# A change to a kernel

A Trainium2 kernel in Tile for eight cores. Each change is traced through the code before it is run; then its result is given, and at the end why.

## The inputs

From the reference program:

~~~python
kernel_name = 'mk_perceiver_d1_seqx_r2_0ef1a9'
~~~

The reference program's inputs, by name, type and shape, before any split over the cores:

~~~text
x: bfloat16 [1, 512, 512]
ctx_1024: bfloat16 [1, 8192, 512]
L0_xattn_Wq: bfloat16 [512, 512]
L0_xattn_bq: bfloat16 [512]
L0_xattn_Wk: bfloat16 [512, 512]
L0_xattn_bk: bfloat16 [512]
L0_xattn_Wv: bfloat16 [512, 512]
L0_xattn_bv: bfloat16 [512]
L0_xattn_We: bfloat16 [512, 512]
L0_xattn_be: bfloat16 [512]
L0_attn_W_qkva: bfloat16 [1536, 512]
L0_attn_gamma: bfloat16 [512]
L0_ffn_gate_w: bfloat16 [16, 512]
L0_ffn_w1: bfloat16 [16, 512, 512]
L0_ffn_w2: bfloat16 [16, 512, 512]
L0_ffn_shared_gu: bfloat16 [1024, 512]
L0_ffn_shared_down: bfloat16 [512, 512]
~~~

## The kernel

This version passes the check below.

~~~python
import concourse.bass as bass
import concourse.tile as tile
from concourse import mybir
BF = mybir.dt.bfloat16
F32 = mybir.dt.float32
I32 = mybir.dt.int32
ACT = mybir.ActivationFunctionType
ALU = mybir.AluOpType
AX = mybir.AxisListType
GROUPS = [list(range(8))]
SCALE = 1.0 / (32.0 ** 0.5)
LN_EPS = 1e-5
BIG = 1e26
MAGIC = float(0x5F3759DF)
TINY = LN_EPS * 1e-24 / 512.0
def input_shard_spec():
    every = ("core_a", "core_b", "hbm")
    return {
        "ctx_1024": (None, every, None),
        "L0_ffn_w1": (every, None, None),
        "L0_ffn_w2": (every, None, None),
    }
def kernel(tc, ins, outs):
    nc = tc.nc
    out = outs[0]
    pid = nc.partition_id()
    with tc.sbuf_pool(name="sb", bufs=1) as sb, \
            tc.psum_pool(name="ps", bufs=1, reuse_waits="tile") as psp, \
            tc.sbuf_pool(name="pp", bufs=6) as pp, \
            tc.manual_schedule():
        kept = {}
        def T(shape, dt, name):
            key = (name, *shape)
            if key not in kept:
                kept[key] = sb.tile(shape, dt, name=name)
            return kept[key]
        names = [0]
        def bank(b, shape=(128, 512)):
            names[0] += 1
            return psp.tile(list(shape), F32, name=f"b{names[0]}", offset=b * 2048)
        ring = [7]
        turn = [0]
        def ps_tile():
            turn[0] += 1
            return bank(ring[turn[0] % len(ring)])
        x = ins["x"][0]
        ctx = ins["ctx_1024"][0]
        xt = [T([128, 2, 512], BF, f"xt{c}") for c in range(2)]
        ctxT = [T([128, 4, 512], BF, f"ctxT{h}") for h in range(2)]
        wq = T([128, 4, 512], BF, "wq")
        wk = T([128, 4, 512], BF, "wk")
        wv = T([128, 4, 512], BF, "wv")
        we = T([128, 4, 512], BF, "we")
        w1T = [T([128, 4, 512], BF, f"w1T{e}") for e in range(2)]
        w2T = [T([128, 4, 512], BF, f"w2T{e}") for e in range(2)]
        wqg = T([128, 4, 1536], BF, "wqkvaT")
        guT = T([128, 4, 1024], BF, "guT")
        dnT = T([128, 4, 512], BF, "dnT")
        gwT = T([128, 4, 16], BF, "gwT")
        def wslice(key, lo, hi):
            return ins[key][:, lo:hi].rearrange("(k p) e -> p k e", p=128)
        def xload(c):
            nc.sync.dma_start(out=xt[c][:], in_=x[c * 256:(c + 1) * 256, :].rearrange("(q p) d -> p q d", p=128))
        xload(0)
        xload(1)
        nc.scalar.dma_start(out=wk[:, :, 0:128], in_=wslice("L0_xattn_Wk", 0, 128))
        nc.sync.dma_start_transpose(out=ctxT[0][:], in_=ctx[0:512, :])
        nc.scalar.dma_start(out=wv[:, :, 0:128], in_=wslice("L0_xattn_Wv", 0, 128))
        nc.scalar.preload_act_table_set("natural_log_exp_and_others")
        nc.sync.dma_start(out=wq[:, :, 0:128], in_=wslice("L0_xattn_Wq", 0, 128))
        nc.sync.dma_start_transpose(out=ctxT[1][:], in_=ctx[512:1024, :])
        for w, key in ((wq, "L0_xattn_Wq"), (wk, "L0_xattn_Wk"), (wv, "L0_xattn_Wv")):
            nc.sync.dma_start(out=w[:, :, 128:512], in_=wslice(key, 128, 512))
        nc.sync.dma_start(out=we[:], in_=wslice("L0_xattn_We", 0, 512))
        nc.sync.dma_start_transpose(out=wqg[:], in_=ins["L0_attn_W_qkva"][:, :])
        nc.sync.dma_start_transpose(out=gwT[:], in_=ins["L0_ffn_gate_w"][:, :])
        nc.sync.dma_start_transpose(out=guT[:], in_=ins["L0_ffn_shared_gu"][:, :])
        for e in range(2):
            nc.sync.dma_start_transpose(out=w1T[e][:], in_=ins["L0_ffn_w1"][e])
        nc.sync.dma_start_transpose(out=dnT[:], in_=ins["L0_ffn_shared_down"][:, :])
        for e in range(2):
            nc.sync.dma_start_transpose(out=w2T[e][:], in_=ins["L0_ffn_w2"][e])
        identb = T([128, 128], BF, "identb")
        nc.gpsimd.memset(identb[:], 1.0)
        nc.gpsimd.affine_select(out=identb[:], in_=identb[:], pattern=[[-1, 128]], compare_op=ALU.is_equal,
                                fill=0.0, base=0, channel_multiplier=1)
        braw = T([16, 128], BF, "braw")
        for i, key in enumerate(("L0_xattn_bq", "L0_xattn_be", "L0_attn_gamma", "L0_xattn_bv")):
            nc.gpsimd.dma_start(out=braw[4 * i:4 * i + 4, :], in_=ins[key][:].rearrange("(k p) -> k p", p=128))
        bcol = T([128, 16], F32, "bcol")
        bq, be, gam = (bcol[:, 4 * i:4 * i + 4] for i in range(3))
        bvh = T([128, 4], BF, "bvh")
        be2 = T([128, 4], F32, "be2")
        ones = T([128, 128], BF, "ones")
        nc.vector.memset(ones[:], 1.0 / 512.0)
        kT = T([128, 4, 1024], BF, "kT")
        qT = T([128, 4, 2, 256], BF, "qT")
        vaug = T([128, 8, 16, 33], BF, "vaug")
        nc.vector.memset(vaug[:, :, :, 32:33], 1.0)
        carry = [T([128, 4, 17], F32, f"carry{c}") for c in range(2)]
        nc.vector.memset(carry[0][:], 0.0)
        sel2 = T([128, 2, 32], BF, "sel2")
        nc.gpsimd.memset(sel2[:], 0.0)
        sel = sel2[:, 0, 0:16]
        own = T([128, 16], BF, "own")
        nc.gpsimd.tensor_copy(own[:], identb[:, bass.ds(pid * 16, 16)])
        def make_sel():
            self32 = T([128, 16], F32, "self32")
            nc.vector.tensor_reduce(out=self32[:], in_=identb[:].rearrange("p (r a) -> p a r", a=16), axis=AX.X, op=ALU.add)
            nc.vector.tensor_copy(sel, self32[:])
            nc.vector.tensor_copy(sel2[:, 1, 16:32], self32[:])
        epsb = T([128, 1], F32, "epsb")
        nc.vector.memset(epsb[:], LN_EPS)
        def warm(n, t):
            for i in range(n):
                nc.tensor.matmul(t[:, 0:128], lhsT=ones[:], rhs=ones[:], start=True, stop=True)
        def bc(ap, n=4):
            return ap.unsqueeze(1).to_broadcast([128, n, ap.shape[-1]])
        def rsqrt(out_, v, n, tag, eng=nc.vector):
            t = T([128, n], F32, "nr" + tag)
            eng.tensor_scalar(out=out_.bitcast(I32), in0=v.bitcast(I32), scalar1=-0.5, scalar2=MAGIC,
                              op0=ALU.mult, op1=ALU.add)
            for _ in range(2):
                eng.tensor_tensor(out=t[:], in0=out_, in1=out_, op=ALU.mult)
                if eng is nc.vector:
                    eng.scalar_tensor_tensor(out=t[:], in0=t[:], scalar=-0.5, in1=v, op0=ALU.mult, op1=ALU.mult)
                    eng.scalar_tensor_tensor(out=out_, in0=t[:], scalar=1.5, in1=out_, op0=ALU.add, op1=ALU.mult)
                else:
                    eng.tensor_tensor(out=t[:], in0=t[:], in1=v, op=ALU.mult)
                    eng.tensor_scalar(out=t[:], in0=t[:], scalar1=-0.5, scalar2=1.5, op0=ALU.mult, op1=ALU.add)
                    eng.tensor_tensor(out=out_, in0=out_, in1=t[:], op=ALU.mult)
        def biases(t):
            nc.tensor.matmul(t[:, 0:16], lhsT=braw[:], rhs=identb[0:16, 0:16], start=True, stop=True)
            nc.vector.tensor_copy(bcol[:], t[:, 0:16])
            nc.vector.tensor_copy(bvh[:], bcol[:, 12:16])
        xn0 = [T([128, 2, 512], BF, f"xn0_{c}") for c in range(2)]
        xc = [T([128, 4, 256], BF, f"xc{c}") for c in range(2)]
        mv = [T([128, 2, 2], F32, f"mv{c}") for c in range(2)]
        rstd = [T([128, 2], F32, f"rstd{c}") for c in range(2)]
        def x_stats(c, q):
            st = T([128, 2, 6], F32, f"bn{c}")
            nc.vector.bn_stats(out=st[:, q, :], in_=xt[c][:, q, :])
            nc.vector.bn_aggr(out=mv[c][:, q, :], in_=st[:, q, :])
        def x_rstd(c):
            nc.scalar.activation(rstd[c][:], mv[c][:, :, 1], ACT.Ln, bias=epsb[:])
            nc.scalar.activation(rstd[c][:], rstd[c][:], ACT.Exp, scale=-0.5)
        def x_norm(c):
            for q in range(2):
                nc.vector.tensor_scalar(out=xn0[c][:, q, :], in0=xt[c][:, q, :], scalar1=mv[c][:, q, 0:1],
                                        scalar2=rstd[c][:, q:q + 1], op0=ALU.subtract, op1=ALU.mult)
        def x_turn(c, half, t, eng="dve"):
            for i in range(2):
                m = 2 * half + i
                for q in range(2):
                    nc.tensor.matmul(t[:, i * 256 + q * 128:i * 256 + (q + 1) * 128], lhsT=xn0[c][:, q, m * 128:(m + 1) * 128],
                                     rhs=identb[:], start=(i == 0 and q == 0), stop=(i == 1 and q == 1))
            dst = xc[c][:, 2 * half:2 * half + 2, :].rearrange("p m t -> p (m t)")
            if eng == "act":
                nc.scalar.activation(dst, t, ACT.Identity)
            else:
                nc.vector.tensor_copy(dst, t)
        def q_proj(pairs, t):
            for i, (c, g) in enumerate(pairs):
                for k in range(4):
                    nc.tensor.matmul(t[:, i * 256:(i + 1) * 256], lhsT=wq[:, k, g * 128:(g + 1) * 128], rhs=xc[c][:, k, :],
                                     start=(i == 0 and k == 0), stop=(i == len(pairs) - 1 and k == 3))
            for i, (c, g) in enumerate(pairs):
                nc.vector.tensor_scalar(out=qT[:, g, c, :], in0=t[:, i * 256:(i + 1) * 256], scalar1=bq[:, g:g + 1], scalar2=None,
                                        op0=ALU.add)
        def k_proj(g, h, t, eng="dve"):
            for k in range(4):
                nc.tensor.matmul(t, lhsT=wk[:, k, g * 128:(g + 1) * 128], rhs=ctxT[h][:, k, :], start=(k == 0), stop=(k == 3))
            dst = kT[:, g, h * 512:(h + 1) * 512]
            if eng == "act":
                nc.scalar.activation(dst, t, ACT.Identity)
            else:
                nc.vector.tensor_copy(dst, t)
        def v_proj(g, h, t):
            for i in range(4):
                for k in range(4):
                    nc.tensor.matmul(t[:, i * 128:(i + 1) * 128], lhsT=ctxT[h][:, k, i * 128:(i + 1) * 128],
                                     rhs=wv[:, k, g * 128:(g + 1) * 128], start=(i == 0 and k == 0), stop=(i == 3 and k == 3))
            nc.vector.tensor_copy(vaug[:, 4 * h:4 * h + 4, 4 * g:4 * g + 4, 0:32],
                                  t.rearrange("p (i h e) -> p i h e", i=4, h=4))
        r1 = [[T([128, 2, 2, 128], BF, f"r1_{c}_{g}") for g in range(4)] for c in range(2)]
        r2 = [T([128, 8, 16], F32, f"r2_{c}") for c in range(2)]
        r3 = [T([128, 8, 4, 32], BF, f"r3_{c}") for c in range(2)]
        rw = [T([128, 2, 16], F32, f"rw_{c}") for c in range(2)]
        r4 = [[T([128, 512], BF, f"r4_{c}_{q}") for q in range(2)] for c in range(2)]
        r5 = [[T([128, 512], BF, f"r5_{c}_{q}") for q in range(2)] for c in range(2)]
        every = [t for c in range(2) for t in (*r1[c], r2[c], r3[c], rw[c], *r4[c], *r5[c])]
        def scores(i, c, g, ktp, safe=False):
            ts = [bank(2 * ((2 * i + pr) % 3), (128, 2, 2, 256)) for pr in range(2)]
            for kt in range(2):
                for pr in range(2):
                    for hh in range(2):
                        j = 2 * pr + hh
                        ko = (2 * ktp + kt) * 128
                        nc.tensor.matmul(ts[pr][:, hh, kt, :], lhsT=kT[32 * j:32 * j + 32, g, ko:ko + 128],
                                         rhs=qT[32 * j:32 * j + 32, g, c, :], start=not safe or kt == 0, stop=not safe)
            if safe:
                for j in range(4):
                    for kt in range(2):
                        nc.tensor.matmul(ts[j // 2][:, j % 2, kt, :], lhsT=pick[32 * j:32 * j + 32, 4 * g + j, :],
                                         rhs=mT[c][32 * j:32 * j + 32, :],
                                         start=False, stop=kt == 1)
            ps = []
            for pr in range(2):
                p = pp.tile([128, 2, 2, 256], BF, name="P")
                nc.scalar.activation(p[:], ts[pr][:], ACT.Exp, scale=SCALE)
                ps.append(p)
            return ps
        def av(g, ktp, pr, p, acc):
            for kt in range(2):
                for hh in range(2):
                    j = 2 * pr + hh
                    for qc in range(2):
                        first = ktp == 0 and pr == 0 and kt == 0 and hh == 0 and qc == 0
                        last = ktp == 3 and pr == 1 and kt == 1 and hh == 1 and qc == 1
                        nc.tensor.matmul(acc[:, qc, j, :], lhsT=p[:, hh, kt, qc * 128:(qc + 1) * 128],
                                         rhs=vaug[:, 2 * ktp + kt, 4 * g + j, :], start=first, stop=last)
        def finish_group(c, g, acc, cc, sems):
            ob = T([128, 2, 2, 128], BF, f"ob{c}_{g}")
            dst = ob[:, :, 1, :].rearrange("p q (h e) -> p q h e", e=32)
            if g == 3:
                sb4 = T([128, 2, 4, 1], F32, f"sb4_{c}_{g}")
                nc.vector.tensor_copy(sb4[:], acc[:, :, :, 32:33])
            nc.vector.tensor_copy(ob[:, :, 0, :].rearrange("p q (h e) -> p q h e", e=32), acc[:, :, :, 0:32])
            if g == 3 and c == 1:
                nc.scalar.activation(dst, sb4[:].to_broadcast([128, 2, 4, 32]), ACT.Identity)
            elif g == 3:
                nc.vector.tensor_copy(dst, sb4[:].to_broadcast([128, 2, 4, 32]))
            else:
                sb4 = T([128, 2, 4, 1], BF, f"sb4_{c}_{g}")
                nc.vector.tensor_copy(sb4[:], acc[:, :, :, 32:33])
                nc.gpsimd.tensor_copy(dst, sb4[:].to_broadcast([128, 2, 4, 32]))
            inc = cc.remote_dma_broadcast_einops(
                r1[c][g][:].rearrange("p q v e -> p (q v e)"), ob[:].rearrange("p q v e -> p (q v e)"),
                remote_sem=sems[max(g - 2, 0)], rearrange="R (S a) f -> S (R a) f")
            if g == 3:
                cc.wait_inc(sems[1], inc, acquire=[r1[c][3][:]])
            elif g == 2:
                cc.wait_inc(sems[0], 3 * inc, acquire=[r1[c][i][:] for i in range(3)])
        an = [T([128, 4, 32], BF, f"an{c}") for c in range(2)]
        u = [T([128, 4, 32], F32, f"u{c}") for c in range(2)]
        X = [{}, {}]
        def merge(c, gs):
            n = len(gs)
            po = ps_tile()
            for i, g in enumerate(gs):
                r = r1[c][g]
                for v in range(2):
                    for q in range(2):
                        o = (v * n + i) * 32 + 16 * q
                        nc.tensor.matmul(po[:, o:o + 16], lhsT=r[:, q, v, :], rhs=sel,
                                         start=(i == 0 and q == 0 and v == 0), stop=(i == n - 1 and q == 1 and v == 1))
            w = n * 32
            rs = T([128, w], F32, f"rS{c}_{gs[0]}")
            sl = slice(gs[0], gs[-1] + 1)
            nc.vector.reciprocal(rs[:], po[:, w:2 * w])
            nc.vector.tensor_tensor(out=an[c][:, sl, :].rearrange("p g t -> p (g t)"), in0=po[:, 0:w], in1=rs[:], op=ALU.mult)
            nc.vector.tensor_tensor(out=u[c][:, sl, :].rearrange("p g t -> p (g t)"), in0=po[:, w:2 * w], in1=rs[:], op=ALU.max)
        xb = [T([128, 4, 2, 16], F32, f"xb{c}") for c in range(2)]
        xbc = [T([128, 4, 32], F32, f"xbc{c}") for c in range(2)]
        xbh = T([128, 4, 2, 32], BF, "xbh")
        wem = T([128, 4, 128], BF, "wem")
        def own_x(t):
            for m in range(4):
                for k in range(4):
                    nc.tensor.matmul(t[:, 256 + m:257 + m], lhsT=we[:, k, m * 128:(m + 1) * 128], rhs=bvh[:, k:k + 1],
                                     start=(m == 0 and k == 0), stop=False)
            for c in range(2):
                for m in range(4):
                    for q in range(2):
                        o = ((c * 4 + m) * 2 + q) * 16
                        nc.tensor.matmul(t[:, o:o + 16], lhsT=xt[c][:, q, m * 128:(m + 1) * 128], rhs=own[:],
                                         start=False, stop=(o == 240))
            nc.vector.tensor_tensor(out=be2[:], in0=t[:, 256:260], in1=be, op=ALU.add)
            for c in range(2):
                nc.vector.tensor_tensor(out=xb[c][:].rearrange("p m q a -> p m (q a)"),
                                        in0=t[:, c * 128:(c + 1) * 128].rearrange("p (m s) -> p m s", m=4),
                                        in1=be2[:].unsqueeze(2).to_broadcast([128, 4, 32]), op=ALU.add)
                nc.vector.tensor_copy(xbh[:, :, c, :], xb[c][:].rearrange("p m q a -> p m (q a)"))
        def centre_x(t):
            for m in range(4):
                nc.tensor.matmul(t[:, 0:64], lhsT=ones[:], rhs=xbh[:, m].rearrange("p c t -> p (c t)"), start=(m == 0), stop=(m == 3))
            for c in range(2):
                nc.vector.tensor_tensor(out=xbc[c][:], in0=xb[c][:].rearrange("p m q a -> p m (q a)"),
                                        in1=bc(t[:, c * 32:(c + 1) * 32]), op=ALU.subtract)
        def we_mean(g):
            s = T([128, 1], F32, f"wes{g}")
            nc.vector.tensor_reduce(out=s[:], in_=we[:, g, :], axis=AX.X, op=ALU.add)
            nc.vector.tensor_scalar(out=wem[:, g, :], in0=s[:].to_broadcast([128, 128]), scalar1=-1.0 / 512.0, scalar2=None,
                                    op0=ALU.mult)
        eps2 = {}
        for tag, val in (("a", TINY * 2.0 ** 42), ("f", LN_EPS)):
            eps2[tag] = T([128, 1], F32, "eps2" + tag)
            nc.vector.memset(eps2[tag][:], val)
        ln21 = T([128, 1], F32, "ln21")
        nc.vector.memset(ln21[:], 21.0 * 0.6931471805599453)
        def out_proj(c, gs, xp, first, last):
            for g in gs:
                for m in range(4):
                    wm = we[:, g, m * 128:(m + 1) * 128]
                    a = an[c][:, g, :]
                    nc.tensor.matmul(xp[:, m * 32:(m + 1) * 32], lhsT=wm, rhs=a, start=(first and g == gs[0] and m == 0), stop=False)
                    nc.tensor.matmul(xp[:, m * 32:(m + 1) * 32], lhsT=wem[:, g, :], rhs=a, start=False, stop=(last and m == 3 and g == gs[-1]))
        def out_plain(c, xq):
            for g in range(4):
                for m in range(4):
                    nc.tensor.matmul(xq[:, m * 32:(m + 1) * 32], lhsT=we[:, g, m * 128:(m + 1) * 128], rhs=an[c][:, g, :],
                                     start=(g == 0 and m == 0), stop=(g == 3 and m == 3))
        def v3(ap):
            return ap.rearrange("p (m t) -> p m t", m=4)
        def inv_std(c, tag, st):
            rs = T([128, 32], F32, f"rs{tag}{c}")
            if c == 0:
                v = T([128, 32], F32, f"v{tag}{c}")
                nc.vector.tensor_scalar(out=v[:], in0=st[:, 0:32], scalar1=0.0 if tag == "a" else LN_EPS, scalar2=TINY,
                                        op0=ALU.add, op1=ALU.max)
                rsqrt(rs[:], v[:], 32, f"{tag}{c}")
            else:
                up = 2.0 ** 42 if tag == "a" else 1.0
                nc.scalar.activation(rs[:], st[:, 0:32], ACT.Ln, scale=up, bias=eps2[tag][:])
                nc.scalar.activation(rs[:], rs[:], ACT.Exp, scale=-0.5, bias=ln21[:] if tag == "a" else 0.0)
            return rs
        def square_mean(c, tag, d):
            sq = T([128, 4, 32], BF, f"sq{tag}{c}")
            nc.vector.tensor_tensor(out=sq[:], in0=d[:], in1=d[:], op=ALU.mult)
            X[c]["sq" + tag] = sq
        def mean_mm(*srcs):
            st = ps_tile()
            for i in range(4 * len(srcs)):
                nc.tensor.matmul(st[:, 0:32], lhsT=ones[:], rhs=srcs[i // 4][:, i % 4], start=(i == 0), stop=(i == 4 * len(srcs) - 1))
            return st
        def s1_first(c, gs, t=None):
            X[c]["xp"] = ps_tile() if t is None else t
            out_proj(c, gs, X[c]["xp"], True, gs[-1] == 3)
        def s1_last(c):
            d = X[c]["d"] = T([128, 4, 32], F32, f"d{c}")
            nc.vector.tensor_tensor(out=d[:], in0=v3(X[c]["xp"][:, 0:128]), in1=xbc[c][:], op=ALU.add)
            square_mean(c, "a", d)
        def s2(c):
            d = X[c]["d"]
            st = mean_mm(X[c]["sqa"])
            rs = inv_std(c, "a", st)
            xn = X[c]["xn"] = T([128, 4, 32], BF, f"xn{c}")
            nc.vector.scalar_tensor_tensor(out=xn[:], in0=bc(rs[:]), scalar=TINY ** -0.5, in1=d[:], op0=ALU.min, op1=ALU.mult)
        def s2_x1(c):
            x1 = X[c]["x1"] = T([128, 4, 32], F32, f"x1_{c}")
            xq = ps_tile()
            out_plain(c, xq)
            nc.vector.tensor_tensor(out=x1[:], in0=v3(xq[:, 0:128]), in1=xb[c][:].rearrange("p m q a -> p m (q a)"), op=ALU.add)
        def s3(c, cc, sems):
            for _ in s3_parts(c, cc, sems):
                pass
        def s3_parts(c, cc, sems):
            xn = X[c]["xn"]
            if len(ring) > 2:
                ha, hv, hq = (ps_tile()[:, 0:128] for _ in range(3))
            else:
                hp = ps_tile()
                ha, hv, hq = (hp[:, i * 128:(i + 1) * 128] for i in range(3))
            for j, (h, e0) in enumerate(((ha, 8), (hv, 4), (hq, 0))):
                if j == 2 and c == 0:
                    yield
                for i in range(4):
                    for k in range(4):
                        lone = len(ring) > 2
                        nc.tensor.matmul(h[:, i * 32:(i + 1) * 32], lhsT=wqg[:, k, (e0 + i) * 128:(e0 + i + 1) * 128], rhs=xn[:, k, :],
                                         start=(i == 0 and k == 0 and (lone or j == 0)),
                                         stop=(i == 3 and k == 3 and (lone or j == 2)))
            tz = T([128, 4, 2, 16], F32, f"tz{c}")
            a, a0 = az[c], a0z[c]
            ypl = T([128, 2, 128], F32, f"ypl{c}")
            pl, yl = ypl[:, 0, :], ypl[:, 1, :]
            tv = tz[:].rearrange("p m q t -> p (m q) t")
            nc.scalar.activation(tz[:].rearrange("p m q t -> p (m q t)"), ha, ACT.Tanh, scale=0.5)
            nc.vector.tensor_scalar(out=a[:, :, 1:16], in0=tv[:, :, 1:16], scalar1=0.5, scalar2=0.5, op0=ALU.mult, op1=ALU.add)
            nc.vector.tensor_scalar(out=a0[:, :, 0:1], in0=tv[:, :, 0:1], scalar1=0.5, scalar2=0.5, op0=ALU.mult, op1=ALU.add)
            a2 = a[:].rearrange("p s t -> p (s t)")
            nc.vector.tensor_tensor_scan(out=yl, data0=a2, data1=hv,
                                         initial=0.0, op0=ALU.mult, op1=ALU.add)
            nc.vector.tensor_tensor_scan(out=pl, data0=a2, data1=a0[:].rearrange("p s t -> p (s t)"),
                                         initial=0.0, op0=ALU.mult, op1=ALU.add)
            cy = T([128, 16], F32, f"cy{c}")
            nc.vector.tensor_copy(cy[:], ypl[:].rearrange("p v (s t) -> p (v s) t", t=16)[:, :, 15])
            inc = cc.remote_dma_broadcast_einops(r2[c][:], cy[:], remote_sem=sems[2], repeat="R p f -> S p R f")
            cc.wait_inc(sems[2], inc, acquire=[r2[c][:]])
            X[c]["gate"] = pl, yl, hq
        def s3_tail(c):
            pl, yl, hq = X[c]["gate"]
            nc.vector.tensor_tensor(out=yl, in0=yl, in1=hq, op=ALU.mult)
            nc.vector.tensor_tensor(out=pl, in0=pl, in1=hq, op=ALU.mult)
            X[c]["pl"], X[c]["yl"] = pl, yl
        def s3_add(c):
            yl = X[c]["yl"]
            nc.vector.tensor_tensor(out=yl, in0=yl, in1=X[c]["x1"][:].rearrange("p m t -> p (m t)"), op=ALU.add)
            ylh = X[c]["ylh"] = T([128, 4, 32], BF, f"ylh{c}")
            nc.vector.tensor_copy(ylh[:], v3(yl))
            if c == 1:
                nc.vector.tensor_copy(yaz[1][:, :, 0], carry[0][:, :, 16])
        def s4(c):
            pa, ya = paz[c], yaz[c]
            rr = r2[c][:].rearrange("p r (v m q) -> p v m q r", v=2, m=4, q=2)
            nc.vector.tensor_copy(pa[:, :, 1:17].rearrange("p m (q r) -> p m q r", q=2), rr[:, 0])
            nc.vector.tensor_copy(ya[:, :, 1:17].rearrange("p m (q r) -> p m q r", q=2), rr[:, 1])
            nc.vector.tensor_tensor_scan(out=carry[c][:].rearrange("p m s -> p (m s)"),
                                         data0=pa[:].rearrange("p m s -> p (m s)"),
                                         data1=ya[:].rearrange("p m s -> p (m s)"),
                                         initial=0.0, op0=ALU.mult, op1=ALU.add)
            x2 = X[c]["x2"] = T([128, 4, 32], F32, f"x2_{c}")
            mine = carry[c][:, :, 0:16].rearrange("p m (q r) -> p m q r", q=2)[:, :, :, bass.ds(pid, 1)]
            x2h = X[c]["x2h"] = T([128, 4, 32], BF, f"x2h{c}")
            for dst in (x2h, x2):
                nc.vector.tensor_tensor(out=dst[:].rearrange("p m (q t) -> p m q t", q=2),
                                        in0=X[c]["pl"].rearrange("p (m q t) -> p m q t", m=4, q=2),
                                        in1=mine.to_broadcast([128, 4, 2, 16]), op=ALU.mult)
            nc.vector.tensor_tensor(out=x2[:], in0=x2[:], in1=v3(X[c]["yl"]), op=ALU.add)
        def s5(c, between=lambda: None):
            x2 = X[c]["x2"]
            mt = mean_mm(X[c]["ylh"], X[c]["x2h"])
            between()
            d3 = X[c]["d3"] = T([128, 4, 32], F32, f"d{c}")
            nc.vector.tensor_tensor(out=d3[:], in0=x2[:], in1=bc(mt[:, 0:32]), op=ALU.subtract)
            square_mean(c, "f", d3)
        def s6(c, cc, sems, between=lambda: None):
            d3 = X[c]["d3"]
            st = mean_mm(X[c]["sqf"])
            between()
            rs = inv_std(c, "f", st)
            xf = X[c]["xf"] = T([128, 4, 32], F32, f"xf{c}")
            xh = X[c]["xh"] = T([128, 4, 32], BF, f"xh{c}")
            nc.vector.tensor_tensor(out=xh[:], in0=d3[:], in1=bc(rs[:]), op=ALU.mult)
            inc = cc.remote_dma_broadcast_einops(r3[c][:].rearrange("p r m t -> p r (m t)"), xh[:].rearrange("p m t -> p (m t)"),
                                                 remote_sem=sems[3], repeat="R p f -> S p R f")
            cc.wait_inc(sems[3], inc, acquire=[r3[c][:]])
            nc.vector.tensor_tensor(out=xf[:], in0=d3[:], in1=bc(rs[:]), op=ALU.mult)
        def s7_router(c, t=None):
            xf = X[c]["xf"]
            lg = ps_tile() if t is None else t
            for k in range(4):
                nc.tensor.matmul(lg[0:32, 0:16], lhsT=xf[:, k, :], rhs=gwf[:, k, :], start=(k == 0), stop=(k == 3))
            t8 = T([32, 8], F32, f"t8{c}")
            lgs = T([32, 16], F32, f"lgs{c}")
            nc.vector.tensor_copy(lgs[:], lg[0:32, 0:16])
            nc.vector.max(out=t8[:], in_=lgs[:])
            nm = T([32, 1], F32, f"nm{c}")
            nc.vector.tensor_scalar(out=nm[:], in0=t8[:, 0:1], scalar1=-1.0, scalar2=None, op0=ALU.mult)
            ex = T([32, 16], F32, f"ex{c}")
            X[c]["router"] = lgs, t8, nm, ex
        def s7_exp(c):
            lgs, t8, nm, ex = X[c]["router"]
            nc.scalar.activation(ex[:], lgs[:], ACT.Exp, bias=nm[:])
        def s7_weights(c, cc, sems):
            lgs, t8, nm, ex = X[c]["router"]
            wt = T([32, 16], F32, f"wt{c}")
            ws = T([32, 1], F32, f"ws{c}")
            nc.vector.scalar_tensor_tensor(out=wt[:], in0=lgs[:], scalar=t8[:, 3:4], in1=ex[:], op0=ALU.is_ge, op1=ALU.mult)
            nc.vector.tensor_reduce(out=ws[:], in_=wt[:], axis=AX.X, op=ALU.add)
            nc.vector.reciprocal(ws[:], ws[:])
            nc.vector.tensor_scalar(out=wt[:], in0=wt[:], scalar1=ws[:, 0:1], scalar2=None, op0=ALU.mult)
            inc = cc.remote_dma_broadcast_einops(rw[c][:], wt[:], remote_sem=sems[4], repeat="R (q a) f -> S (R a) q f",
                                                 sizes={"a": 16})
            cc.wait_inc(sems[4], inc, acquire=[rw[c][:]])
        def s7_shared(c, t=None):
            xh = X[c]["xh"]
            gp = ps_tile() if t is None else t
            for i in range(8):
                for k in range(4):
                    nc.tensor.matmul(gp[:, i * 32:(i + 1) * 32], lhsT=guT[:, k, i * 128:(i + 1) * 128], rhs=xh[:, k, :],
                                     start=(i == 0 and k == 0), stop=(i == 7 and k == 3))
            X[c]["gp"] = gp
        def s7_sh(c):
            gp = X[c]["gp"]
            sg = T([128, 128], F32, f"sg{c}")
            sh = X[c]["sh"] = T([128, 4, 32], BF, f"sh{c}")
            nc.scalar.activation(sg[:], gp[:, 0:128], ACT.Silu)
            nc.vector.tensor_tensor(out=sh[:].rearrange("p m t -> p (m t)"), in0=sg[:], in1=gp[:, 128:256], op=ALU.mult)
        def s8(c, n, t=None, part=(0, 1)):
            e, i2 = divmod(n, 2)
            if n == 0:
                X[c]["hid"] = T([128, 2, 4, 256], BF, f"hid{c}")
            if part[0] == 0:
                X[c]["h", n] = ps_tile() if t is None else t
            h = X[c]["h", n]
            for i in part:
                for k in range(4):
                    io = (2 * i2 + i) * 128
                    nc.tensor.matmul(h[:, i * 256:(i + 1) * 256], lhsT=w1T[e][:, k, io:io + 128],
                                     rhs=r3[c][:, :, k, :].rearrange("p r (q a) -> p q r a", a=16),
                                     start=(i == 0 and k == 0), stop=(i == 1 and k == 3))
        def s8_hid(c, n):
            e, i2 = divmod(n, 2)
            nc.scalar.activation(X[c]["hid"][:, e, 2 * i2:2 * i2 + 2].rearrange("p i t -> p (i t)"), X[c]["h", n][:], ACT.Silu)
        def s9_w(c):
            wmy = X[c]["wmy"] = T([128, 2, 2], F32, f"wmy{c}")
            nc.vector.tensor_copy(wmy[:], rw[c][:, :, bass.ds(pid * 2, 2)])
        def s9(c, q, e, lo=0, hi=4):
            hid = X[c]["hid"]
            if lo == 0:
                X[c]["o", q, e] = ps_tile()
            o = X[c]["o", q, e]
            for i in range(lo, hi):
                nc.tensor.matmul(o[:], lhsT=hid[:, e, i, 128 * q:128 * q + 128], rhs=w2T[e][:, i, :],
                                 start=(i == 0), stop=(i == 3))
        def s9_halves(c, q, cc, sems):
            hid = X[c]["hid"]
            pt = T([128, 512], BF, f"pt{c}_{q}")
            for h in range(2):
                o = ps_tile()
                sl = slice(256 * h, 256 * h + 256)
                for i in range(4):
                    nc.tensor.matmul(o[:, 0:256], lhsT=hid[:, 1, i, 128 * q:128 * q + 128], rhs=w2T[1][:, i, sl],
                                     start=(i == 0), stop=(i == 3))
                nc.vector.scalar_tensor_tensor(out=pt[:, sl], in0=o[:, 0:256], scalar=X[c]["wmy"][:, q, 1:2],
                                               in1=X[c]["o0", q][:, sl], op0=ALU.mult, op1=ALU.add)
            s9_out(c, q, pt, cc, sems)
        def s9_scale(c, q):
            o0 = X[c]["o0", q] = pp.tile([128, 512], F32, name="s")
            nc.scalar.activation(o0[:], X[c]["o", q, 0][:], ACT.Identity, scale=X[c]["wmy"][:, q, 0:1])
        def s9_send(c, q, cc, sems):
            pt = T([128, 512], BF, f"pt{c}_{q}")
            nc.vector.scalar_tensor_tensor(out=pt[:], in0=X[c]["o", q, 1][:], scalar=X[c]["wmy"][:, q, 1:2],
                                           in1=X[c]["o0", q][:], op0=ALU.mult, op1=ALU.add)
            s9_out(c, q, pt, cc, sems)
        def s9_out(c, q, pt, cc, sems):
            inc = cc.remote_dma_broadcast_einops(r4[c][q][:], pt[:], remote_sem=sems[5 + q], rearrange="R (S a) f -> S (R a) f")
            cc.wait_inc(sems[5 + q], inc, acquire=[r4[c][q][:]])
        def s10(c):
            dp = ps_tile()
            for m in range(4):
                for i in range(4):
                    nc.tensor.matmul(dp[:, m * 32:(m + 1) * 32], lhsT=dnT[:, i, m * 128:(m + 1) * 128], rhs=X[c]["sh"][:, i, :],
                                     start=(m == 0 and i == 0), stop=(m == 3 and i == 3))
            X[c]["dp"] = dp
        def s10_add(c):
            dp, x3 = X[c]["dp"], X[c]["x2"]
            nc.vector.tensor_tensor(out=x3[:], in0=x3[:], in1=v3(dp[:, 0:128]), op=ALU.add)
            hi = X[c]["hi"] = T([128, 4, 32], BF, f"hi{c}")
            lo = X[c]["lo"] = T([128, 4, 32], BF, f"lo{c}")
            eng = nc.vector if c else nc.gpsimd
            eng.tensor_copy(hi[:], x3[:])
            eng.tensor_tensor(out=lo[:], in0=x3[:], in1=hi[:], op=ALU.subtract)
        def s10_res(c):
            t = ps_tile()
            for m in range(4):
                for part in ("hi", "lo"):
                    nc.tensor.matmul(t[0:32, m * 128:(m + 1) * 128], lhsT=X[c][part][:, m, :], rhs=identb[:],
                                     start=(m == 0 and part == "hi"), stop=(m == 3 and part == "lo"))
            res = X[c]["res"] = T([32, 512], F32, f"res{c}")
            nc.scalar.activation(res[:], t[0:32, :], ACT.Identity)
        def s11_ready(c, q, halves):
            X[c]["fp", q] = halves
            for h, t in enumerate(halves):
                for m in range(2):
                    for part in ("hi", "lo"):
                        nc.tensor.matmul(t[0:16, m * 128:(m + 1) * 128], lhsT=X[c][part][:, 2 * h + m, 16 * q:16 * q + 16],
                                         rhs=identb[:], start=(m == 0 and part == "hi"), stop=False)
        def s11_sum(c, q, cc, sems):
            fo = T([16, 512], BF, f"fs{c}_{q}")
            for h, t in enumerate(X[c]["fp", q]):
                sl = slice(256 * h, 256 * h + 256)
                nc.tensor.matmul(t[0:16, 0:256], lhsT=sel, rhs=r4[c][q][:, sl], start=False, stop=True)
                if h:
                    nc.vector.tensor_copy(fo[:, sl], t[0:16, 0:256])
                else:
                    nc.scalar.activation(fo[:, sl], t[0:16, 0:256], ACT.Identity)
            s11_out(c, q, fo[:], cc, sems)
        def s11(c, q, cc, sems):
            fp = ps_tile()
            fo = T([32, 512], BF, f"fo{c}_{q}")
            nc.tensor.matmul(fp[0:32, :], lhsT=sel2[:, q, :], rhs=r4[c][q][:], start=True, stop=True)
            nc.vector.tensor_tensor(out=fo[:], in0=fp[0:32, :], in1=X[c]["res"][:], op=ALU.add)
            s11_out(c, q, fo[16 * q:16 * q + 16, :], cc, sems)
        def s11_out(c, q, fo, cc, sems):
            inc = cc.remote_dma_broadcast_einops(r5[c][q][:], fo, remote_sem=sems[7 + q], repeat="R a f -> S (R a) f")
            cc.wait_inc(sems[7 + q], inc, acquire=[r5[c][q][:]])
            nc.sync.dma_start(out=out[0, c * 256 + q * 128:c * 256 + (q + 1) * 128, :], in_=r5[c][q][:])
        okb = [T([128, 128], BF, f"ok{c}") for c in range(2)]
        cnt = T([128, 1], F32, "cnt")
        rc = T([128, 8], F32, "rc")
        flag = T([128, 1], I32, "flag")
        def guard(c):
            nc.gpsimd.tensor_scalar(out=okb[c][:], in0=u[c][:].rearrange("p g t -> p (g t)"), scalar1=BIG, scalar2=None,
                                    op0=ALU.is_le)
        def guard_send(cc, sem):
            t = ps_tile()
            for c in range(2):
                nc.tensor.matmul(t[:, 0:128], lhsT=ones[:], rhs=okb[c][:], start=c == 0, stop=c == 1)
            junk = T([128, 128], F32, "junk")
            nc.scalar.activation(junk[:], t[:, 0:128], ACT.Identity, accum_out=cnt[:])
            inc = cc.remote_dma_broadcast_einops(rc[:].unsqueeze(2), cnt[:], remote_sem=sem, repeat="R p f -> S p R f")
            cc.wait_inc(sem, inc, acquire=[rc[:]])
        def guard_read():
            n = 8
            while n > 1:
                n //= 2
                nc.gpsimd.tensor_tensor(out=rc[:, 0:n], in0=rc[:, 0:n], in1=rc[:, n:2 * n], op=ALU.add)
            nc.gpsimd.tensor_scalar(out=flag[:], in0=rc[:, 0:1], scalar1=511.9, scalar2=None, op0=ALU.is_lt)
        def row_max(cc, sem):
            mx = T([128, 4, 16], F32, "mx")
            gm = T([128, 64], F32, "gm")
            m2 = T([128, 2], F32, "m2")
            hl = T([128, 4, 4, 2, 16], BF, "hl")
            for cq in range(4):
                c, qc = divmod(cq, 2)
                for hd in range(16):
                    g, j = divmod(hd, 4)
                    for h in range(2):
                        t = ps_tile()
                        nc.tensor.matmul(t[:], lhsT=qT[32 * j:32 * j + 32, g, c, qc * 128:(qc + 1) * 128],
                                         rhs=kT[32 * j:32 * j + 32, g, h * 512:(h + 1) * 512], start=True, stop=True)
                        nc.vector.tensor_reduce(out=m2[:, h:h + 1], in_=t[:], axis=AX.X, op=ALU.max)
                    nc.vector.tensor_tensor(out=mx[:, cq, hd:hd + 1], in0=m2[:, 0:1], in1=m2[:, 1:2], op=ALU.max)
            inc = cc.remote_dma_broadcast_einops(rm[:], mx[:].rearrange("p c h -> p (c h)"), remote_sem=sem,
                                                 repeat="R p f -> S p R f")
            cc.wait_inc(sem, inc, acquire=[rm[:]])
            nc.vector.tensor_reduce(out=gm[:], in_=rm[:].rearrange("p r f -> p f r"), axis=AX.X, op=ALU.max)
            g3 = gm[:].rearrange("p (c h) -> p c h", c=4)
            for j in range(4):
                nc.vector.tensor_copy(hl[:, :, j, 0, :], g3)
                nc.vector.tensor_tensor(out=hl[:, :, j, 1, :], in0=g3, in1=hl[:, :, j, 0, :], op=ALU.subtract)
            for cq in range(4):
                c, qc = divmod(cq, 2)
                t = ps_tile()
                nc.tensor.matmul(t[:, 0:128], lhsT=hl[:, cq].rearrange("p j v h -> p (j v h)"), rhs=identb[:], start=True, stop=True)
                nc.vector.tensor_copy(mT[c][:, qc * 128:(qc + 1) * 128], t[:, 0:128])
            nc.vector.tensor_scalar(out=pick, in0=sel.unsqueeze(2).to_broadcast([128, 16, 128]), scalar1=-1.0, scalar2=None,
                                    op0=ALU.mult)
        rm = T([128, 8, 64], F32, "rm")
        mT = [T([128, 256], BF, f"mT{c}") for c in range(2)]
        pick = wq[:].rearrange("p k (h e) -> p (k h) e", e=128)
        gwf = T([128, 4, 16], F32, "gwf")
        az, a0z, paz, yaz = ([T(sh, F32, f"{n}{c}") for c in range(2)] for n, sh in
                             (("az", [128, 8, 16]), ("a0z", [128, 8, 16]), ("paz", [128, 4, 17]), ("yaz", [128, 4, 17])))
        for t in (*az, *a0z, *paz, *yaz):
            nc.gpsimd.memset(t[:], 0.0)
        beside = dict(enumerate((
            (v_proj, 0, 0), (k_proj, 0, 1), (v_proj, 0, 1), (q_proj, [(1, 0), (0, 1)]),
            (k_proj, 1, 0), (v_proj, 1, 0), (k_proj, 1, 1), (v_proj, 1, 1), (q_proj, [(0, 2), (0, 3)]),
            (k_proj, 2, 0), (k_proj, 2, 1), (v_proj, 2, 0), (v_proj, 2, 1), (k_proj, 3, 0), (k_proj, 3, 1),
            (v_proj, 3, 0), (v_proj, 3, 1), (q_proj, [(1, 1), (1, 2)]), (q_proj, [(1, 3)]), (own_x,), (centre_x,))))
        order = [(0, 0), (1, 0), (0, 1), (0, 2), (0, 3), (1, 1), (1, 2), (1, 3)]
        steps = [(c, g, ktp) for c, g in order for ktp in range(4)]
        wt_ = bank(6)
        x_stats(0, 0)
        x_stats(0, 1)
        x_rstd(0)
        x_stats(1, 0)
        x_norm(0)
        x_stats(1, 1)
        warm(55, wt_)
        x_turn(0, 0, bank(0)[:])
        x_turn(0, 1, bank(1)[:], eng="act")
        x_rstd(1)
        biases(bank(2))
        k_proj(0, 0, bank(4)[:], eng="act")
        x_norm(1)
        q_proj([(0, 0)], bank(3))
        x_turn(1, 0, bank(5)[:])
        x_turn(1, 1, bank(4)[:])
        for k in range(4):
            nc.gpsimd.tensor_scalar(out=wqg[:, k, :], in0=wqg[:, k, :], scalar1=gam[:, k:k + 1], scalar2=None, op0=ALU.mult)
        nc.gpsimd.tensor_copy(gwf[:], gwT[:])
        with tc.collective(replica_groups=GROUPS, shared_outs=[t[:] for t in (rc, *every)], sems=19) as cc:
            sems = [cc.sems[0:9], cc.sems[9:18]]
            P = {}
            acc = {}
            def do_av(i, pr):
                c, g, ktp = steps[i]
                if (c, g) not in acc:
                    acc[c, g] = bank(6, (128, 2, 4, 33))
                av(g, ktp, pr, P[i][pr], acc[c, g])
                if ktp == 3 and pr == 1:
                    finish_group(c, g, acc[c, g], cc, sems[c])
            s0, s1 = sems
            gates = s3_parts(0, cc, s0)
            plan = [
                (43, lambda: merge(0, [0, 1, 2])),
                (45, lambda: merge(0, [3])),
                (46, lambda: (s1_first(0, [0, 1, 2, 3]), s1_last(0))),
                (48, lambda: s2(0)),
                (51.5, lambda: next(gates)),
                (53, lambda: next(gates, None)),
                (54, lambda: s3_tail(0)),
                (57, lambda: (s2_x1(0), s3_add(0), s4(0))),
                (59.5, lambda: s5(0)),
                (61, lambda: s6(0, cc, s0)),
                (62, lambda: warm(10, bank(7))),
                (63, lambda: merge(1, [0, 1])),
                (64, lambda: (merge(1, [2]), s7_router(0, bank(2)), s7_shared(0, bank(3)))),
            ]
            dve = {14: make_sel, 16: lambda: we_mean(0), 17: lambda: we_mean(1), 18: lambda: we_mean(2), 19: lambda: we_mean(3)}
            n = len(steps)
            ring[:] = [6]
            def place(h):
                while plan and plan[0][0] <= h:
                    plan.pop(0)[1]()
            for i in range(n + 1):
                if i < n:
                    c, g, ktp = steps[i]
                    P[i] = scores(i, c, g, ktp)
                    place(2 * i - 0.5)
                if i >= 1:
                    do_av(i - 1, 0)
                turned = i >= 1 and steps[i - 1][2] == 3
                if turned:
                    do_av(i - 1, 1)
                if i == 3:
                    nc.scalar.preload_act_table_set("exp_and_others")
                if i in beside:
                    fn, *args = beside[i]
                    fn(*args, ps_tile()[:])
                else:
                    place(2 * i)
                if i == 0:
                    ring[:] = [7]
                if i >= 1 and not turned:
                    do_av(i - 1, 1)
                place(2 * i + 1)
                if i in dve:
                    dve[i]()
            assert not plan
            LN, SILU = "natural_log_exp_and_others", "silu_and_others"
            ring[:] = [4, 5, 0, 1, 2, 3]
            turn[0] = -1
            s7_exp(0)
            nc.scalar.preload_act_table_set(LN)
            s1_first(1, [0, 1, 2], bank(6))
            merge(1, [3])
            guard(0)
            guard(1)
            s8(0, 0, part=(0,))
            out_proj(1, [3], X[1]["xp"], False, True)
            s1_last(1)
            s8(0, 0, part=(1,))
            s8(0, 1, bank(7), part=(0,))
            s2(1)
            nc.scalar.preload_act_table_set(SILU)
            s8(0, 1, part=(1,))
            s8(0, 2, part=(0,))
            s7_weights(0, cc, s0)
            ring[:] = [2, 4, 0]
            turn[0] = -1
            s3(1, cc, s1)
            ring[:] = [6, 2, 4, 5, 3, 0, 1, 7]
            turn[0] = -1
            s8_hid(0, 0)
            s8_hid(0, 1)
            s7_sh(0)
            s2_x1(1)
            s8(0, 2, part=(1,))
            s3_tail(1)
            s3_add(1)
            s8_hid(0, 2)
            s8(0, 3)
            s8_hid(0, 3)
            s10(0)
            nc.scalar.preload_act_table_set(LN)
            s9(0, 0, 0)
            s4(1)
            s9_w(0)
            s10_add(0)
            s9_scale(0, 0)
            s9(0, 0, 1, 0, 2)
            s5(1, lambda: (s9(0, 0, 1, 2, 4), s9(0, 1, 0, 0, 1)))
            guard_send(cc, cc.sems[18])
            s6(1, cc, s1, lambda: s9(0, 1, 0, 1, 4))
            s9_send(0, 0, cc, s0)
            s7_router(1)
            s7_shared(1)
            s7_exp(1)
            nc.scalar.preload_act_table_set(SILU)
            s7_weights(1, cc, s1)
            s9_scale(0, 1)
            s9(0, 1, 1)
            s9_send(0, 1, cc, s0)
            s7_sh(1)
            s10_res(0)
            s8(1, 0)
            s8_hid(1, 0)
            guard_read()
            s8(1, 1)
            s8_hid(1, 1)
            s8(1, 2)
            s8_hid(1, 2)
            s11(0, 0, cc, s0)
            s8(1, 3)
            s8_hid(1, 3)
            s9_w(1)
            s9(1, 0, 0)
            s9_scale(1, 0)
            s9(1, 1, 0)
            s9_scale(1, 1)
            s9(1, 0, 1)
            s9_send(1, 0, cc, s1)
            s9_halves(1, 1, cc, s1)
            s10(1)
            s10_add(1)
            s11(0, 1, cc, s0)
            s11_ready(1, 0, [ps_tile(), ps_tile()])
            s11_ready(1, 1, [ps_tile(), ps_tile()])
            s11_sum(1, 0, cc, s1)
            s11_sum(1, 1, cc, s1)
        redo = nc.values_load(flag[0:1, 0:1], min_val=0, max_val=1, skip_runtime_bounds_check_because="a comparison's result")
        with tc.If(redo > 0):
            with tc.collective(replica_groups=GROUPS, shared_outs=[t[:] for t in (rm, *every)], sems=19) as cc:
                sems = [cc.sems[0:9], cc.sems[9:18]]
                ring[:] = [7]
                row_max(cc, cc.sems[18])
                for c in range(2):
                    sm = sems[c]
                    X[c] = {}
                    for g in range(4):
                        ac = bank(6, (128, 2, 4, 33))
                        for ktp in range(4):
                            ps = scores(ktp, c, g, ktp, safe=True)
                            for pr in range(2):
                                av(g, ktp, pr, ps[pr], ac)
                        finish_group(c, g, ac, cc, sm)
                    ring[:] = [0, 1, 2, 3, 4, 5]
                    merge(c, [0, 1, 2, 3])
                    s1_first(c, [0, 1, 2, 3])
                    s1_last(c)
                    s2(c)
                    s2_x1(c)
                    s3(c, cc, sm)
                    s3_tail(c)
                    s3_add(c)
                    s4(c)
                    s5(c)
                    s6(c, cc, sm)
                    s7_shared(c)
                    s7_sh(c)
                    s7_router(c)
                    s7_exp(c)
                    s7_weights(c, cc, sm)
                    s9_w(c)
                    for n in range(4):
                        s8(c, n)
                        s8_hid(c, n)
                    for q in range(2):
                        for e in range(2):
                            s9(c, q, e)
                        s9_scale(c, q)
                        s9_send(c, q, cc, sm)
                    s10(c)
                    s10_add(c)
                    s10_res(c)
                    for q in range(2):
                        s11(c, q, cc, sm)
                    ring[:] = [7]
~~~

## The check

Each version is built for the chip and then run in the instruction-level simulator with its race detector on. The run must end, and the outputs must be finite and agree with the reference within bounds. A version can fail by a data race, a semaphore race, a deadlock, NaN or inf, wrong values, a read of memory that it has not written, or a refusal by the build. The simulator fills memory that was never written with NaN and refuses most reads of bytes that still belong to an earlier tile. Tile gives a tile its slot at its first write; tiles of one tag take their slots in the order in which the code first writes them, while other ready work may be reordered; a deadlock over slots is found when the kernel is built.

## Change 1, to the kernel above

~~~diff
--- before.py
+++ after.py
@@ -244,7 +244,7 @@
         an = [T([128, 4, 32], BF, f"an{c}") for c in range(2)]
         u = [T([128, 4, 32], F32, f"u{c}") for c in range(2)]
         X = [{}, {}]
-        def merge(c, gs):
+        def merge(c, gs, late=False):
             n = len(gs)
             po = ps_tile()
             for i, g in enumerate(gs):
@@ -259,7 +259,11 @@
             sl = slice(gs[0], gs[-1] + 1)
             nc.vector.reciprocal(rs[:], po[:, w:2 * w])
             nc.vector.tensor_tensor(out=an[c][:, sl, :].rearrange("p g t -> p (g t)"), in0=po[:, 0:w], in1=rs[:], op=ALU.mult)
-            nc.vector.tensor_tensor(out=u[c][:, sl, :].rearrange("p g t -> p (g t)"), in0=po[:, w:2 * w], in1=rs[:], op=ALU.max)
+            def merge_u():
+                nc.vector.tensor_tensor(out=u[c][:, sl, :].rearrange("p g t -> p (g t)"), in0=po[:, w:2 * w], in1=rs[:], op=ALU.max)
+            if late:
+                return merge_u
+            merge_u()
         xb = [T([128, 4, 2, 16], F32, f"xb{c}") for c in range(2)]
         xbc = [T([128, 4, 32], F32, f"xbc{c}") for c in range(2)]
         xbh = T([128, 4, 2, 32], BF, "xbh")
@@ -477,19 +481,19 @@
             sh = X[c]["sh"] = T([128, 4, 32], BF, f"sh{c}")
             nc.scalar.activation(sg[:], gp[:, 0:128], ACT.Silu)
             nc.vector.tensor_tensor(out=sh[:].rearrange("p m t -> p (m t)"), in0=sg[:], in1=gp[:, 128:256], op=ALU.mult)
-        def s8(c, n, t=None, part=(0, 1)):
+        def s8(c, n, t=None, lo=0, hi=8):
             e, i2 = divmod(n, 2)
-            if n == 0:
+            if n == 0 and lo == 0:
                 X[c]["hid"] = T([128, 2, 4, 256], BF, f"hid{c}")
-            if part[0] == 0:
+            if lo == 0:
                 X[c]["h", n] = ps_tile() if t is None else t
             h = X[c]["h", n]
-            for i in part:
-                for k in range(4):
-                    io = (2 * i2 + i) * 128
-                    nc.tensor.matmul(h[:, i * 256:(i + 1) * 256], lhsT=w1T[e][:, k, io:io + 128],
-                                     rhs=r3[c][:, :, k, :].rearrange("p r (q a) -> p q r a", a=16),
-                                     start=(i == 0 and k == 0), stop=(i == 1 and k == 3))
+            for ik in range(lo, hi):
+                i, k = divmod(ik, 4)
+                io = (2 * i2 + i) * 128
+                nc.tensor.matmul(h[:, i * 256:(i + 1) * 256], lhsT=w1T[e][:, k, io:io + 128],
+                                 rhs=r3[c][:, :, k, :].rearrange("p r (q a) -> p q r a", a=16),
+                                 start=(ik == 0), stop=(ik == 7))
         def s8_hid(c, n):
             e, i2 = divmod(n, 2)
             nc.scalar.activation(X[c]["hid"][:, e, 2 * i2:2 * i2 + 2].rearrange("p i t -> p (i t)"), X[c]["h", n][:], ACT.Silu)
@@ -687,8 +691,8 @@
                 (57, lambda: (s2_x1(0), s3_add(0), s4(0))),
                 (59.5, lambda: s5(0)),
                 (61, lambda: s6(0, cc, s0)),
-                (62, lambda: warm(10, bank(7))),
-                (63, lambda: merge(1, [0, 1])),
+                (61.5, lambda: X[1].update(mu=merge(1, [0, 1], late=True))),
+                (62, lambda: warm(10, bank(2))),
                 (64, lambda: (merge(1, [2]), s7_router(0, bank(2)), s7_shared(0, bank(3)))),
             ]
             dve = {14: make_sel, 16: lambda: we_mean(0), 17: lambda: we_mean(1), 18: lambda: we_mean(2), 19: lambda: we_mean(3)}
@@ -728,45 +732,44 @@
             s7_exp(0)
             nc.scalar.preload_act_table_set(LN)
             s1_first(1, [0, 1, 2], bank(6))
+            X[1]["mu"]()
+            s8(0, 0, hi=4)
             merge(1, [3])
             guard(0)
             guard(1)
-            s8(0, 0, part=(0,))
             out_proj(1, [3], X[1]["xp"], False, True)
             s1_last(1)
-            s8(0, 0, part=(1,))
-            s8(0, 1, bank(7), part=(0,))
+            s8(0, 0, lo=4)
+            s8(0, 1, bank(7), hi=2)
             s2(1)
             nc.scalar.preload_act_table_set(SILU)
-            s8(0, 1, part=(1,))
-            s8(0, 2, part=(0,))
+            s8(0, 1, lo=2)
+            s8(0, 2, hi=2)
             s7_weights(0, cc, s0)
-            ring[:] = [2, 4, 0]
+            ring[:] = [2, 5, 0]
             turn[0] = -1
             s3(1, cc, s1)
             ring[:] = [6, 2, 4, 5, 3, 0, 1, 7]
             turn[0] = -1
             s8_hid(0, 0)
             s8_hid(0, 1)
-            s7_sh(0)
             s2_x1(1)
-            s8(0, 2, part=(1,))
+            s8(0, 2, lo=2)
             s3_tail(1)
             s3_add(1)
             s8_hid(0, 2)
             s8(0, 3)
             s8_hid(0, 3)
-            s10(0)
             nc.scalar.preload_act_table_set(LN)
             s9(0, 0, 0)
             s4(1)
+            s7_sh(0)
             s9_w(0)
-            s10_add(0)
             s9_scale(0, 0)
-            s9(0, 0, 1, 0, 2)
-            s5(1, lambda: (s9(0, 0, 1, 2, 4), s9(0, 1, 0, 0, 1)))
+            s5(1, lambda: s9(0, 0, 1, 0, 3))
+            s10(0)
+            s6(1, cc, s1, lambda: (s9(0, 0, 1, 3, 4), s10_add(0), s9(0, 1, 0), s10_res(0)))
             guard_send(cc, cc.sems[18])
-            s6(1, cc, s1, lambda: s9(0, 1, 0, 1, 4))
             s9_send(0, 0, cc, s0)
             s7_router(1)
             s7_shared(1)
@@ -777,7 +780,6 @@
             s9(0, 1, 1)
             s9_send(0, 1, cc, s0)
             s7_sh(1)
-            s10_res(0)
             s8(1, 0)
             s8_hid(1, 0)
             guard_read()
~~~

### Trace

1. The hunks in order.
   - `merge` gains `late`. Its last DVE instruction, the write of `u` from `po[:, w:2 * w]`, becomes a closure.
   - `s8` replaces `part` with `lo, hi` over eight matmuls.
   - Plan: the warm-up moves from bank 7 to bank 2. `merge(1, [0, 1])` moves from 63 to 61.5 with `late=True`, and its closure is kept in `X[1]["mu"]`.
   - Tail: `X[1]["mu"]()` runs after `s1_first(1, [0, 1, 2], bank(6))`. `s8(0, 0, hi=4)` moves ahead of `merge(1, [3])`, and the s8 splits become 4, 2 and 2.
   - The ring for `s3(1)` becomes [2, 5, 0].
   - `s7_sh(0)`, `s10(0)`, `s10_add(0)`, `s10_res(0)`, `guard_send` and parts of `s9` move.

2. s8. With `i, k = divmod(ik, 4)`, ik=0 gives (0,0) with start, ik=3 gives (0,3), ik=4 gives (1,0), and ik=7 gives (1,3) with stop. These are the old indices. For (0,0) the calls cover 0..3 and 4..7; for (0,1) and (0,2) they cover 0..1 and 2..7. `hid` is made once, at n=0 and lo=0, and the second half finds `X[c]["h", n]`. Only the first matmul starts the bank, and columns 256..511 overwrite because their bits were cleared at ik=0. The default 0..8 serves the other callers. This hunk is clean.

3. When the early merge runs. `place(2 * i - 0.5)` at i=31 is 61.5, after `scores(31)`. Step 27 is (1,2,3), so `finish_group(1, 2)` runs at i=28 and issues `cc.wait_inc(sems[0], 3 * inc, acquire=...)` for r1[1][0..2]. Three broadcasts increment that semaphore and one wait takes them all. The merge at i=31 comes after it, so the data is there.

4. The warm-up in bank 2. Scores of step 30 use 2*(60%3)=0 and 2*(61%3)=2, so banks 0-1 and 2-3. Step 31 uses banks 4-5 and 0-1. At 62 (i=31) the warm tile in bank 2 follows the step 30 tile, whose only reader is the Exp already issued on ACT inside `scores(30)`. `s7_router(0, bank(2))` at 64 follows the warm matmuls on PE. Nothing circular arises here.

5. Tail rings. After `turn[0] = -1` with [4, 5, 0, 1, 2, 3]: `s8(0, 0)` takes 4, `merge(1, [3])` takes 5, the mean in `s2(1)` takes 0, `s8(0, 2)` takes 1. Could `s3(1)` land on a live tile? It takes 2, 5 and 0. Bank 2 held the router logits, copied to `lgs`; bank 5's merge readers and bank 0's mean reader were issued earlier. The swap of 4 for 5 matches the new order, since bank 4 is still held for `s8_hid(0, 0)`.

6. Next ring [6, 2, 4, 5, 3, 0, 1, 7]: `s2_x1` 6, `s8(0, 3)` 2, `s9(0, 0, 0)` 4, mean of `s5` 5, `s9(0, 0, 1)` 3, `s10(0)` 0, mean of `s6` 1, `s9(0, 1, 0)` 7, `s10_res` 6, `guard_send` 2, router 4, shared 5, `s9(0, 1, 1)` 3, `s8(1, 0)` 0, `s8(1, 1)` 1, `s8(1, 2)` 7, `s11(0, 0)` 6, `s8(1, 3)` 2. Bank 3 holds `gp` of core half 0 from `s7_shared(0, bank(3))`; the moved `s7_sh(0)` reads it before bank 3 is taken by `s9(0, 0, 1)`. Bank 0's `hq` is read by `s3_tail(1)` before `s10(0)`. Bank 3 is next taken after `s9_send(0, 0)`, and bank 7 after `s9_scale(0, 1)`. All these lifetimes end first.

7. Moved producers. `s10(0)` reads `sh`, written by the `s7_sh(0)` that precedes it. `s10_add(0)` writes `hi` and `lo` before `s10_res(0)` reads them, and also follows `s4(0)`'s x2. `res` is read only by `s11(0, q)`, later. The Silu of `s7_sh(0)` now follows the LN preload; the recovery branch already mixes Silu and Exp with no preload, so getting a table that holds Silu does not rest on the preload lines. The Trainium skill states that a pass of the compiler back end puts a load before each activation needing one.

8. The deferred read. `merge(1, [0, 1], late=True)` takes `po = ps_tile()`. `ring[:] = [7]` was set at i=0 and nothing changes it until after the loop, so this tile A is at bank 7. n=2, w=64: columns 0..63 hold the numerators, 64..127 the sums. `rs` is `rS1_0`, kept separately. The read of `po[:, 64:128]` by `merge_u` is now issued after the loop.

9. Does another tile take bank 7 before that? At i=32, after `do_av(31, 1)`, `place(64)` runs `merge(1, [2])`. Its `po = ps_tile()` also gives bank 7: tile B, created and written while tile A still has a reader to come. The offset fixes the address, so B cannot go elsewhere.

10. Does column use save it? B has n=1, w=32, and writes columns 0..63. The Trainium skill's PSUM page says the first matmul of a group clears bits and not data, so the bytes 64..127 would physically keep A's sums. The reuse wait, however, is by tile, and a tile's release depends on all its accessors, the deferred read among them. The untouched columns do not shorten that wait.

11. The cycle. B's first PE matmul waits for A's release, which needs `merge_u` of A on DVE. In DVE order under `tc.manual_schedule()` come first B's `nc.vector.reciprocal(rs[:], po[:, w:2 * w])`, its multiply and its max, and only later `X[1]["mu"]()`. The reciprocal needs B's matmuls. PE waits for DVE's later instruction; DVE waits for PE. There is no second bank and no alternative order.

12. Values. `guard(1)` follows `X[1]["mu"]()` in the text, so `u[1]` would be complete when read; no separate fault there.

13. Weighing. Steps 2 to 7 hold. The overlap of A and B at bank 7 is on every schedule. It should appear as a slot cycle at the build. The remaining chance of a pass rests on tracking by bytes, which steps 8 to 10 show would find columns 64..127 intact. The forecast is a deadlock.

Verdict before the run: it deadlocks (chance of passing: 12 in 100).

### Result

The version deadlocked.

~~~text
concourse.bass_interp.DeadlockException: Deadlock detected!
Tile b112_1904 (needed by I-1905, InstMatmult from kernel.py::255) is waiting for a slot of tag 'offset=14336 bytes=2048 bufs=1 align_bytes=32' of pool 'ps' (bufs=1); all of that tag's slots are held by b110_1842.
If the tiles on a line above must be live at the same time, raise bufs= for their tag or give some of them another tag.
If tiles on the same bytes must be live at the same time, give one of them other bytes, for example with offset= or a larger ring window.
Core 0, ins I-1906, InstMatmult from kernel.py::255 deadlocked waiting for instruction I-1905, InstMatmult from kernel.py::255 to start in instruction I-1906
Core 0, ins I-1907, InstMatmult from kernel.py::255 deadlocked waiting for instruction I-1905, InstMatmult from kernel.py::255 to start in instruction I-1907
Core 0, ins I-1910, InstReciprocal from kernel.py::260 deadlocked waiting for instruction I-1905, InstMatmult from kernel.py::255 to complete in instruction I-1910
Core 0, ins I-1910, InstReciprocal from kernel.py::260 deadlocked waiting for instruction I-1907, InstMatmult from kernel.py::255 to complete in instruction I-1910
Core 0, ins I-1910, InstReciprocal from kernel.py::260 deadlocked waiting for instruction I-1908, InstMatmult 
~~~

## Trying a fix

Steps 8 to 11 already found it. Offset 14336 is bank 7: b110_1842 is the late `merge(1, [0, 1])` tile, and b112_1904 is the `merge(1, [2])` tile. I-1905 is its first matmul, for which I-1910, its reciprocal, waits. The second tile needs another bank.

~~~diff
--- before.py
+++ after.py
@@ -245,7 +245,7 @@
         u = [T([128, 4, 32], F32, f"u{c}") for c in range(2)]
         X = [{}, {}]
-        def merge(c, gs, late=False):
+        def merge(c, gs, late=False, t=None):
             n = len(gs)
-            po = ps_tile()
+            po = ps_tile() if t is None else t
             for i, g in enumerate(gs):
                 r = r1[c][g]
@@ -694,5 +694,5 @@
                 (61.5, lambda: X[1].update(mu=merge(1, [0, 1], late=True))),
                 (62, lambda: warm(10, bank(2))),
-                (64, lambda: (merge(1, [2]), s7_router(0, bank(2)), s7_shared(0, bank(3)))),
+                (64, lambda: (merge(1, [2], t=bank(1)), s7_router(0, bank(2)), s7_shared(0, bank(3)))),
             ]
             dve = {14: make_sel, 16: lambda: we_mean(0), 17: lambda: we_mean(1), 18: lambda: we_mean(2), 19: lambda: we_mean(3)}
~~~

Bank 1 last held scores of step 31, whose Exp is issued before place(64). The readers of the new tile are issued at once, and `s8(0, 2)` takes bank 1 only later. The late tile keeps bank 7 until `X[1]["mu"]()`, which precedes `s8(0, 1, bank(7), hi=2)`. No storage is added. The later ring order, recounted, shows each last reader ahead of reuse; a fault hidden in the moved tail remains the risk. Chance of passing: 90 in 100.

The patched version passed the check.

The pass confirms that a separate bank for the second merge removes the cycle and that the moved tail hides no further fault the check can see; the patched version was not run on a chip. The patch cures the fault for the check and keeps the deferred read. It gives up no part of the change, but `s8(0, 2)` now follows the merge's reads in bank 1. `t=bank(0)` looks equally open; it was not tried.

## Why change 1 failed

The message shows a tag with one slot, held by the earlier merge's tile. A new tile gets such a slot only after the tile holding it is released, and that release waits for every access of the tile, so also for a read that is issued later. The printed part of the message does not name that read; the code gives it as `merge_u`. Before the change, `merge` issued its last read of `po` before it returned. The next tile in the one-bank ring therefore waited only for instructions already ahead of it. After the change, the last read stands on DVE behind the second merge's reciprocal, which waits for the matmuls that need the slot.

On a chip. The build stops while the instructions are being ordered, so no program exists and nothing reaches a chip.

The trace in hindsight. The forecast was right, and step 11 decided it, resting on the wait by tile in step 10.

Step 10 has one slip of unit. The part of the bank that the second merge leaves unwritten includes fp32 columns 64 to 127, which are bytes 256 to 511 of each partition's bank, not "the bytes 64..127".

One doubt is settled. The unwritten columns did not save the first tile, since the message holds the whole slot for it. The patched version keeps the moved `s8`, `s7_sh`, `s10` and `s9` calls that steps 2 and 5 to 7 cleared.

To carry over. When a change defers a read of a PSUM tile, list every tile placed on the same bank, by a ring or by name, before the deferred read is issued. Then check whether the read waits, through its own engine's order or through any other chain, for an instruction that needs the newer tile.
